# Faster start of the first token projection (its own bias row, earlier loads, fewer clock-filling matmuls) and a new order of the activation-engine work within a pipeline step

A Trainium2 kernel in raw Bass, reviewed for correctness before it was run.

## The reference

~~~python
import numpy as np
import jax
import jax.numpy as jnp
def _softmax(x, axis=-1):
    return jax.nn.softmax(x, axis=axis)
def _gelu(x):
    return jax.nn.gelu(x, approximate=True)
def _silu(x):
    return jax.nn.silu(x)
def _sigmoid(x):
    return jax.nn.sigmoid(x)
def _layernorm(x, axis=-1, eps=1e-05):
    m = jnp.mean(x, axis=axis, keepdims=True)
    v = jnp.var(x, axis=axis, keepdims=True)
    return (x - m) / jnp.sqrt(v + eps)
def _scatter_add(tgt, idx, src, axis=0):
    return tgt.at[idx].add(src)
def _segment_sum(src, seg, n):
    return jax.ops.segment_sum(src, seg, n)
kernel_name = 'mk_audio_tower_d1_tok_audfeat512_r4_70044e'
def setup_inputs(seed: int=0):
    np.random.seed(seed)
    _w = jnp.asarray
    def _rec_inputs():
        import jax
        import jax.numpy as jnp
        _rk = jax.random.key(seed)
        x = 7.22013e-05 + 1.00017 * jax.random.normal(jax.random.fold_in(_rk, 1), (32, 750, 8), jnp.float32)
        return x
    x = _rec_inputs()
    def _L0_tok_setup():
        import jax, jax.numpy as jnp
        import numpy as np
        PATCH_LENGTH = 16
        STRIDE = 8
        D_MODEL = 128
        N_FEATURES = 8
        key = jax.random.key(seed)
        kx, kw, kb = jax.random.split(key, 3)
        x = jax.random.normal(kx, (64, 1024, N_FEATURES), dtype=jnp.float32)
        in_dim = PATCH_LENGTH * N_FEATURES
        bound = 1.0 / np.sqrt(in_dim)
        W = jax.random.uniform(kw, (in_dim, D_MODEL), dtype=jnp.float32, minval=-bound, maxval=bound)
        b = jax.random.uniform(kb, (D_MODEL,), dtype=jnp.float32, minval=-bound, maxval=bound)
        return {'x': x, 'W': W, 'b': b}
    _L0_tok_all = _L0_tok_setup()
    _L0_tok_in = {k: v for k, v in _L0_tok_all.items() if k in ('W', 'b')}
    del _L0_tok_all
    def _L0_attn_setup():
        import jax, jax.numpy as jnp
        import numpy as np
        S_DIM = 128
        E_DIM = 256
        SQRT_S = 128.0 ** 0.5
        EPS = 1e-05
        def _rope(x):
            S = x.shape[1]
            half = x.shape[-1] // 2
            pos = jnp.arange(S, dtype=jnp.float32)
            inv_freq = 10000.0 ** (jnp.arange(half, dtype=jnp.float32) / half)
            sinus = pos[:, None, None] * inv_freq[None, None, :]
            sin, cos = (jnp.sin(sinus), jnp.cos(sinus))
            x1, x2 = (x[..., :half], x[..., half:])
            return jnp.concatenate([x1 * cos - x2 * sin, x2 * cos + x1 * sin], axis=-1)
        key = jax.random.key(seed)
        ks = jax.random.split(key, 8)
        B, S, H = (64, 128, 128)
        uv_dim = 2 * E_DIM + S_DIM
        lim = (6.0 / (H + uv_dim)) ** 0.5
        return {'x': jax.random.normal(ks[0], (B, S, H), dtype=jnp.float32), 'ln_g': jnp.ones((1,), dtype=jnp.float32), 'uv_w': jax.random.uniform(ks[1], (uv_dim, H), minval=-lim, maxval=lim, dtype=jnp.float32), 'uv_b': jnp.zeros((uv_dim,), dtype=jnp.float32), 'gamma': jax.random.uniform(ks[2], (2, S_DIM), dtype=jnp.float32), 'beta': jax.random.uniform(ks[3], (2, S_DIM), dtype=jnp.float32), 'w_bias': jax.random.uniform(ks[4], (2 * S - 1,), dtype=jnp.float32), 'o_w': jax.random.normal(ks[5], (H, E_DIM), dtype=jnp.float32) * 0.02, 'o_b': jnp.zeros((H,), dtype=jnp.float32)}
    _L0_attn_all = _L0_attn_setup()
    _L0_attn_in = {k: v for k, v in _L0_attn_all.items() if k in ('ln_g', 'uv_w', 'uv_b', 'gamma', 'beta', 'w_bias', 'o_w', 'o_b')}
    del _L0_attn_all
    def _L0_ffn_setup():
        import jax, jax.numpy as jnp
        import numpy as np
        FP8_MAX = 448.0
        K, N = (128, 128)
        key = jax.random.key(seed)
        kx, kw = jax.random.split(key)
        x = jax.random.normal(kx, (8, 2048, K), dtype=jnp.float32)
        weight = jax.random.normal(kw, (K, N), dtype=jnp.float32) * 0.02
        return {'x': x, 'weight': weight}
    _L0_ffn_all = _L0_ffn_setup()
    _L0_ffn_in = {k: v for k, v in _L0_ffn_all.items() if k in ('weight',)}
    del _L0_ffn_all
    return {'x': x, 'L0_tok_W': _L0_tok_in['W'], 'L0_tok_b': _L0_tok_in['b'], 'L0_attn_ln_g': _L0_attn_in['ln_g'], 'L0_attn_uv_w': _L0_attn_in['uv_w'], 'L0_attn_uv_b': _L0_attn_in['uv_b'], 'L0_attn_gamma': _L0_attn_in['gamma'], 'L0_attn_beta': _L0_attn_in['beta'], 'L0_attn_w_bias': _L0_attn_in['w_bias'], 'L0_attn_o_w': _L0_attn_in['o_w'], 'L0_attn_o_b': _L0_attn_in['o_b'], 'L0_ffn_weight': _L0_ffn_in['weight']}
def reference(x, L0_tok_W, L0_tok_b, L0_attn_ln_g, L0_attn_uv_w, L0_attn_uv_b, L0_attn_gamma, L0_attn_beta, L0_attn_w_bias, L0_attn_o_w, L0_attn_o_b, L0_ffn_weight):
    import jax
    import jax.numpy as jnp
    def _L0_tok_ref(x, W, b):
        import jax, jax.numpy as jnp
        import numpy as np
        PATCH_LENGTH = 16
        STRIDE = 8
        D_MODEL = 128
        N_FEATURES = 8
        B, L, C = x.shape
        n_patches = (L - PATCH_LENGTH) // STRIDE + 1
        starts = jnp.arange(n_patches) * STRIDE
        idx = starts[:, None] + jnp.arange(PATCH_LENGTH)[None, :]
        patches = x[:, idx, :]
        patches = patches.reshape(B, n_patches, PATCH_LENGTH * C)
        out = jnp.einsum('bnk,kd->bnd', patches, W) + b
        return out
    def _L0_attn_ref(x, ln_g, uv_w, uv_b, gamma, beta, w_bias, o_w, o_b):
        import jax, jax.numpy as jnp
        import numpy as np
        S_DIM = 128
        E_DIM = 256
        SQRT_S = 128.0 ** 0.5
        EPS = 1e-05
        def _rope(x):
            S = x.shape[1]
            half = x.shape[-1] // 2
            pos = jnp.arange(S, dtype=jnp.float32)
            inv_freq = 10000.0 ** (jnp.arange(half, dtype=jnp.float32) / half)
            sinus = pos[:, None, None] * inv_freq[None, None, :]
            sin, cos = (jnp.sin(sinus), jnp.cos(sinus))
            x1, x2 = (x[..., :half], x[..., half:])
            return jnp.concatenate([x1 * cos - x2 * sin, x2 * cos + x1 * sin], axis=-1)
        B, S, H = x.shape
        norm = jnp.linalg.norm(x, axis=-1, keepdims=True) * H ** (-0.5)
        xn = x / jnp.maximum(norm, EPS) * ln_g
        act = jax.nn.silu(xn @ uv_w.T + uv_b)
        u = act[..., :E_DIM]
        v = act[..., E_DIM:2 * E_DIM]
        base = act[..., 2 * E_DIM:]
        base = base[:, :, None, :] * gamma + beta
        base = _rope(base)
        q, k = (base[:, :, 0, :], base[:, :, 1, :])
        qk = jnp.einsum('bsd,btd->bst', q, k)
        idx = jnp.arange(S)[None, :] - jnp.arange(S)[:, None] + (S - 1)
        qk = qk + w_bias[idx]
        kernel = jnp.square(jax.nn.relu(qk / SQRT_S))
        out = u * jnp.einsum('bst,bte->bse', kernel, v)
        out = out @ o_w.T + o_b
        return out + x
    def _L0_ffn_ref(x, weight):
        import jax, jax.numpy as jnp
        import numpy as np
        FP8_MAX = 448.0
        K, N = (128, 128)
        B, S, _ = x.shape
        x2d = x.reshape(-1, K)
        x_amax = jnp.max(jnp.abs(x2d))
        x_scale = FP8_MAX / jnp.maximum(x_amax, 1e-12)
        x_fp8 = jnp.clip(x2d * x_scale, -FP8_MAX, FP8_MAX).astype(jnp.float8_e4m3fn)
        w_amax = jnp.max(jnp.abs(weight))
        w_scale = FP8_MAX / jnp.maximum(w_amax, 1e-12)
        w_fp8 = jnp.clip(weight.T * w_scale, -FP8_MAX, FP8_MAX).astype(jnp.float8_e4m3fn)
        res = jnp.matmul(x_fp8.astype(jnp.float32), w_fp8.astype(jnp.float32).T)
        out = res * (1.0 / x_scale * (1.0 / w_scale))
        return out.reshape(B, S, N).astype(x.dtype)
    h = _L0_tok_ref(x, L0_tok_W, L0_tok_b)
    h = h + _L0_attn_ref(_layernorm(h, axis=-1), L0_attn_ln_g, L0_attn_uv_w, L0_attn_uv_b, L0_attn_gamma, L0_attn_beta, L0_attn_w_bias, L0_attn_o_w, L0_attn_o_b)
    h = h + _L0_ffn_ref(_layernorm(h, axis=-1), L0_ffn_weight)
    return h
_drawn_inputs = setup_inputs
def setup_inputs(seed=0):
    import zlib
    import numpy as np
    out = dict(_drawn_inputs(seed))
    spreads = {'L0_attn_uv_b': (0.0, 0.1), 'L0_attn_o_b': (0.0, 0.1)}
    factors = {'L0_attn_w_bias': 8.0}
    for name, (base, spread) in spreads.items():
        noise = np.random.default_rng([zlib.crc32(name.encode()), seed]).standard_normal(out[name].shape)
        drawn = base * np.exp(spread * noise) if base else spread * noise
        out[name] = jnp.asarray(drawn.astype(out[name].dtype))
    for name, factor in factors.items():
        out[name] = (out[name] * factor).astype(out[name].dtype)
    return out
~~~

## The kernel before

This version passed the check below.

Parts that the change does not touch are left out, as marked.

~~~python
import numpy as np
import concourse.bass as bass
import concourse.mybir as mybir
from concourse.alu_op_type import AluOpType as ALU
from contextlib import ExitStack
F32 = mybir.dt.float32
F32R = mybir.dt.float32r
BF16 = mybir.dt.bfloat16
I32 = mybir.dt.int32
ACT = mybir.ActivationFunctionType
AX = mybir.AxisListType.X
SEQS, FRAMES, CHANNELS = 32, 750, 8
PATCH, STRIDE = 16, 8
S = (FRAMES - PATCH) // STRIDE + 1
D = 128
E = 256
GB = 4
G = SEQS // GB
T = GB * S
TILE = (0, 128, T - 128)
NT = len(TILE)
REPEAT = 2 * 128 - TILE[2]
EPS = 1e-5
FP8_MAX = 448.0
EXPONENT_BITS = 0x7F800000
LEAST_EXPONENT = 2.0 ** -6
ROUNDER = 1.5 * 2.0 ** 20
ROUND_LEAST = ROUNDER * LEAST_EXPONENT
BY_ACT = 2
(C_BU0, C_BU1, C_BBASE, C_GQ, C_GK, C_BQ, C_BK, C_GQS, C_GKS, C_BQS, C_BKS, C_LNG) = range(12)
NCOL = 12
R_B, R_OB, R_VB, NROW = 0, D, 2 * D, 2 * D + E
FILL = (7, 2, 12, 6, 6)
FOLD = 32
K_ID, K_COS, K_SIN, NCONST = 0, D, D + S, D + 2 * S
def build(nc, patches, tok_w, uv_t, o_t, ffn_w, cols, rows, bias_t, consts, out):
    ctx = ExitStack()
    with ctx:
        def sb(name, shape, dt=F32):
            return ctx.enter_context(nc.sbuf_tensor(name, shape, dt))
        def sem(name):
            return ctx.enter_context(nc.semaphore(name))
        wtok = sb("wtok", [D, D])
        wuv = sb("wuv", [D, 2 * E + D])
        wuvh, wuvl = sb("wuvh", [D, 2 * E + D], F32R), sb("wuvl", [D, 2 * E + D], F32R)
        wo = sb("wo", [128, 2, D])
        wffn = sb("wffn", [D, D])
        col = sb("col", [128, NCOL])
        con = sb("con", [128, NCONST])
        biasT = sb("biasT", [S, S])
        rowf = sb("rowf", [FOLD, NROW // FOLD])
        rowp = sb("rowp", [FOLD, 2, NROW // FOLD], F32R)
        row2 = sb("row2", [2, NROW], F32R)
        ones2 = sb("ones2", [2, 128], F32R)
        zeros = sb("zeros", [128, 512], BF16)
        tq = sb("tq", [128, S])
        tk = sb("tk", [128, S])
        expo = sb("expo", [128, 2 * NT])
        warm = sb("warm", [128, 2])
        least = sb("least", [128, 1])
        ident = con[:, K_ID:K_ID + 128]
        xT = [sb(f"xT{p}", [D, T]) for p in (0, 1)]
        xn = [sb(f"xn{p}", [128, NT, D]) for p in (0, 1)]
        xnTh = [sb(f"xnTh{p}", [D, T], F32R) for p in (0, 1)]
        xnTl = [sb(f"xnTl{p}", [D, T], F32R) for p in (0, 1)]
        base = [sb(f"base{p}", [D, T]) for p in (0, 1)]
        bswp = [sb(f"bswp{p}", [D, T]) for p in (0, 1)]
        pcos = [sb(f"pcos{p}", [D, T]) for p in (0, 1)]
        psin = [sb(f"psin{p}", [D, T]) for p in (0, 1)]
        qT = [sb(f"qT{p}", [D, T]) for p in (0, 1)]
        kT = [sb(f"kT{p}", [D, T]) for p in (0, 1)]
        uT = [sb(f"uT{p}", [128, 2, T]) for p in (0, 1)]
        vv = [sb(f"vv{p}", [S, GB, E]) for p in (0, 1)]
        kern = [sb(f"kern{p}", [S, T]) for p in (0, 1)]
        prod = [sb(f"prod{p}", [128, 2, T]) for p in (0, 1)]
        yn = [sb(f"yn{p}", [128, NT, D]) for p in (0, 1)]
        ssum = sb("ssum", [S, T])
        hcur = [sb(f"hcur{p}", [128, NT * D]) for p in (0, 1)]
        bn1, bn2 = sb("bn1", [128, NT, 6]), sb("bn2", [128, NT, 6])
        mv1, mv2 = sb("mv1", [128, NT, 2]), sb("mv2", [128, NT, 2])
        guard = sb("guard", [128, NT])
        powin1, powin2 = sb("powin1", [128, 2 * NT]), sb("powin2", [128, NT])
        rr1, rr2 = sb("rr1", [128, 2 * NT]), sb("rr2", [128, NT])
        nmr2 = sb("nmr2", [128, NT])
        ra1 = [sb(f"ra1{p}", [128, NT]) for p in (0, 1)]
        nmra = [sb(f"nmra{p}", [128, NT]) for p in (0, 1)]
        rxg = sb("rxg", [128, NT])
        nmrx = sb("nmrx", [128, NT])
        h2 = sb("h2", [128, G * NT * D])
        yT = sb("yT", [D, G * T])
        amax = sb("amax", [128, G + 1])
        wmag = sb("wmag", [128, 8])
        xmag = sb("xmag", [128, 8])
        wexp = sb("wexp", [128, D], I32)
        wrnd = sb("wrnd", [128, 3, D])
        wq = sb("wq", [128, D], BF16)
        expn = [sb(f"expn{p}", [128, 2 * T], I32) for p in (0, 1)]
        magic = [sb(f"magic{p}", [128, 2 * T]) for p in (0, 1)]
        summed = [sb(f"summed{p}", [128, 2 * T]) for p in (0, 1)]
        yq = [sb(f"yq{p}", [128, 2 * T], BF16) for p in (0, 1)]
        zz = [sb(f"zz{p}", [128, NT * D]) for p in (0, 1)]
        bank = [ctx.enter_context(nc.psum_tensor(f"bank{i}", [128, 512], F32)) for i in range(8)]
        h_ps, tr_ps, ring, kv_ps, so_ps = (bank[0], bank[4]), bank[1], bank[2:4], bank[5:7], bank[7]
        ffn_ps = [ring, kv_ps]
        x_in = [sem(f"x_in{p}") for p in (0, 1)]
        tokw_in, uv_in, wo_in = sem("tokw_in"), sem("uv_in"), sem("wo_in")
        row_in, col_in, con_in, bias_in, ffnw_in = (sem(n) for n in ("row_in", "col_in", "con_in", "bias_in", "ffnw_in"))
        swapped = [sem(f"swapped{p}") for p in (0, 1)]
        setup, rows_ready, ropes_ready, wq_ready = sem("setup"), sem("rows_ready"), sem("ropes_ready"), sem("wq_ready")
        expo_ready, ones_ready, parts_ready = sem("expo_ready"), sem("ones_ready"), sem("parts_ready")
        wexp_ready = sem("wexp_ready")
        pow0_ready, resid_ready = sem("pow0_ready"), sem("resid_ready")
        zeros_ready, rest_ready, sum1_ready = sem("zeros_ready"), sem("rest_ready"), sem("sum1_ready")
        warm_ready, wuvh_ready, wuvl_ready = sem("warm_ready"), sem("wuvh_ready"), sem("wuvl_ready")
        wmax_part, wmax_all, xmax_part, xmax_all = (sem(n) for n in ("wmax_part", "wmax_all", "xmax_part", "xmax_all"))
        h_ready, xt_ready, ring_ready, qk_ready, kv_ready, o_ready, yt_ready, ffn_ready = (
            sem(n) for n in ("h_ready", "xt_ready", "ring_ready", "qk_ready", "kv_ready", "o_ready", "yt_ready", "ffn_ready"))
        res_ready, xn_ready, xnT_ready, silu_done, yT_ready, xs_ready, z_ready = (
            sem(n) for n in ("res_ready", "xn_ready", "xnT_ready", "silu_done", "yT_ready", "xs_ready",
                             "z_ready"))
        cos_ready, p_ready, pow1_ready, pow2_ready, kern_ready, yn_ready, out_ready = (
            sem(n) for n in ("cos_ready", "p_ready", "pow1_ready", "pow2_ready", "kern_ready", "yn_ready", "out_ready"))
        (raw1, mean1, guard1, powin1_ready, gain_ready, scale_ready, raw2, mean2, powin2_ready, offset2_ready,
         prod_ready, half_ready, rope_ready, h2_ready, h2_kept, sum_ready, low_ready, q_exp, q_magic, q_sum, yq_ready, scales_ready,
         out_scale_ready) = (
            sem(n) for n in ("raw1", "mean1", "guard1", "powin1_ready", "gain_ready", "scale_ready", "raw2", "mean2",
                             "powin2_ready", "offset2_ready", "prod_ready", "half_ready", "rope_ready", "h2_ready",
                             "h2_kept", "sum_ready", "low_ready", "q_exp", "q_magic", "q_sum", "yq_ready",
                             "scales_ready", "out_scale_ready"))
        amax_ready, last_ready = sem("amax_ready"), sem("last_ready")
        out_done = sem("out_done")
        block = ctx.enter_context(nc.Block())
        class Group:
            def __init__(self, half, c):
                self.half, self.c = half, c
                self.par = c % 2
                self.n = 2 * half + c
                self.pair = half + c // 2
            def __add__(self, d):
                return Group(self.half, self.c + d)
            def there(self):
                return not isinstance(self.n, int) or 0 <= self.n < G
            def first(self):
                return isinstance(self.n, int) and self.n == 0
            def last(self):
                return isinstance(self.n, int) and self.n == G - 1
        def wait(eng, s, value):
            if not isinstance(value, int) or value > 0:
                eng.wait_ge(s, value)
        def wait_apart(eng, s, value, passed, count):
            if not isinstance(value, int):
                eng.wait_ge(passed, count)
            wait(eng, s, value)
        FIRST, LOOP_FROM, LOOP_TO, LAST = -3, 1, 5, G
        def steps(eng, step):
            for k in range(FIRST, LOOP_FROM):
                step(Group(0, k))
            with eng.Fori(0, (LOOP_TO - LOOP_FROM) // 2) as i:
                step(Group(i, LOOP_FROM))
                step(Group(i, LOOP_FROM + 1))
            for k in range(LOOP_TO, LAST + 1):
                step(Group(0, k))
        def scores_bank(g):
            return h_ps[0] if g.last() else so_ps
        def store_tiles(eng, n):
            rows_of = h2[:, bass.ts(n, NT * D)].rearrange("p (j d) -> p j d", j=NT)
            eng.dma_start(out[n * T:n * T + 256, :].rearrange("(j p) d -> p j d", p=128),
                          rows_of[:, 0:2, :]).then_inc(out_done, 16)
        def store_ends(eng, q):
            rows_of = h2[:, bass.ts(q, 2 * NT * D)].rearrange("p (g j d) -> p g j d", g=2, j=NT)
            to = out[bass.ts(q, 2 * T), :].rearrange("(g t) d -> g t d", g=2)
            eng.dma_start(to[:, 256:T, :].rearrange("g t d -> t g d"), rows_of[REPEAT:128, :, 2, :]).then_inc(out_done, 16)
        def per_batch(ap, b):
            return ap[:, b * S:(b + 1) * S]
        def by_seq(ap):
            return ap.rearrange("p (b s) -> p b s", b=GB)
        def every_seq(ap, n=128):
            return ap.unsqueeze(1).to_broadcast([n, GB, S])
        @block.sync
        def _(sp):
            def load_x(g):
                sp.dma_start(xT[g.par][:, :], patches[:, bass.ts(g.n, T)]).then_inc(x_in[g.par], 16)
            sp.dma_start(rowf[:, :], rows).then_inc(row_in, 16)
            load_x(Group(0, 0))
            sp.dma_start(wuv[:, :], uv_t).then_inc(uv_in, 16)
            sp.dma_start(con[:, :], consts).then_inc(con_in, 16)
            load_x(Group(0, 1))
            sp.dma_start(col[:, :], cols).then_inc(col_in, 16)
            sp.dma_start(biasT[:, :], bias_t).then_inc(bias_in, 16)
            sp.dma_start(wo[:, :, :], o_t.rearrange("(c p) d -> p c d", p=128)).then_inc(wo_in, 16)
            sp.dma_start(wffn[:, :], ffn_w).then_inc(ffnw_in, 16)
            def step(k):
                g = k + 3
                if g.there() and g.c >= 2:
                    wait(sp, h_ready, g.n - 1)
                    load_x(g)
                g = k + 1
                if g.there():
                    wait(sp, silu_done, 5 * g.n + 1)
                    for lo, hi in ((0, 64), (64, 0)):
                        sp.dma_start(bswp[g.par][lo:lo + 64, :], base[g.par][hi:hi + 64, :]).then_inc(swapped[g.par], 16)
            steps(sp, step)
            for n in range(G - 2):
                sp.wait_ge(out_ready, n + 1)
                store_tiles(sp, n)
                if n % 2 == 1:
                    store_ends(sp, n // 2)
            sp.wait_ge(out_done, 3 * 16 * (G // 2))
        @block.tensor
        def _(pe):
            mm = nc.tensor.matmul
            def ring_use(g, j):
                wait(pe, silu_done, 5 * g.n + j - 1)
                return ring[(g.c + j) % 2]
            def split_product(to, w, x, first, last):
                mm(to, w[0], x[0], start=first, stop=False)
                mm(to, w[1], x[0], start=False, stop=False)
                return mm(to, w[0], x[1], start=False, stop=last)
            def project_features(g, j, lo):
                ps = ring_use(g, j)
                w = wuvh[:, lo:lo + 128], wuvl[:, lo:lo + 128]
                split_product(ps[:, 0:T], w, (xnTh[g.par][:, :], xnTl[g.par][:, :]), True, True).then_inc(ring_ready, 1)
            def keep_clock(bank_, times):
                for _ in range(times):
                    mm(bank_[:, :], zeros[:, 0:128], zeros[:, :], start=True, stop=True)
            pe.wait_ge(zeros_ready, 1)
            keep_clock(kv_ps[1], FILL[0])
            def scores(g):
                if g.there():
                    if not g.last():
                        wait(pe, h2_ready, g.n)
                    else:
                        pe.wait_ge(res_ready, G)
                    wait(pe, rope_ready, 2 * (g.n + 1))
                    for b in range(GB):
                        last = mm(per_batch(scores_bank(g)[0:S, :], b), per_batch(kT[g.par], b), per_batch(qT[g.par], b),
                                  start=True, stop=True)
                    last.then_inc(qk_ready, 1)
            def step(k):
                g = k + 1
                if g.there():
                    if g.c == 0:
                        pe.wait_ge(wuvl_ready, 1)
                    wait(pe, low_ready, g.n + 1)
                    project_features(g, 0, 2 * E)
                g = k + 3
                if g.there():
                    wait(pe, x_in[g.par], 16 * (g.pair + 1))
                    if g.c == 0:
                        pe.wait_ge(tokw_in, 16)
                    wait(pe, res_ready, g.n - 1)
                    ps = h_ps[g.par]
                    for j, t0 in enumerate(TILE):
                        mm(ps[:, j * D:(j + 1) * D], xT[g.par][:, t0:t0 + 128], wtok[:, :], start=(j == 0), stop=False)
                    if g.c == 0:
                        keep_clock(kv_ps[1], FILL[1])
                        pe.wait_ge(ones_ready, 1)
                        pe.wait_ge(rows_ready, 2 * 16)
                    mm(ps[:, 0:NT * D].rearrange("p (j d) -> p j d", j=NT), ones2[:, :],
                       row2[:, R_B:R_B + D].unsqueeze(1).to_broadcast([2, NT, D]),
                       start=False, stop=True).then_inc(h_ready, 1)
                if not k.last():
                    scores(k)
                g = k + 1
                if g.there():
                    for half in range(2):
                        ps = ring_use(g, 1 + half)
                        mm(ps[0:S, :].rearrange("p (b e) -> p b e", b=2), ones2[:, 0:S],
                           row2[:, R_VB:R_VB + E].unsqueeze(1).to_broadcast([2, 2, E]), start=True, stop=False)
                        for b2 in range(2):
                            b = 2 * half + b2
                            x = per_batch(xnTh[g.par], b), per_batch(xnTl[g.par], b)
                            last = split_product(ps[0:S, b2 * E:(b2 + 1) * E], x, (wuvh[:, E:2 * E], wuvl[:, E:2 * E]),
                                                 False, b2 == 1)
                        last.then_inc(ring_ready, 1)
                g = k + 2
                if g.there():
                    if g.c == 0:
                        keep_clock(kv_ps[1], FILL[2])
                        pe.wait_ge(con_in, 16)
                    wait(pe, xn_ready, g.n + 1)
                    for j, t0 in enumerate(TILE):
                        last = nc.tensor.transpose(tr_ps[:, t0:t0 + 128], xn[g.par][:, j, :], ident)
                    last.then_inc(xt_ready, 1)
                    if g.c == 0:
                        keep_clock(kv_ps[1], FILL[4])
                g = k
                if g.there():
                    wait(pe, silu_done, 5 * g.n + 3)
                    wait(pe, prod_ready, 2 * g.n)
                    wait(pe, kern_ready, g.n + 1)
                    for c in range(2):
                        for b in range(GB):
                            last = mm(per_batch(kv_ps[c], b), vv[g.par][:, b, c * 128:(c + 1) * 128],
                                      per_batch(kern[g.par], b), start=True, stop=True)
                        last.then_inc(kv_ready, 1)
                g = k + 1
                if g.there():
                    for c in range(2):
                        project_features(g, 3 + c, c * 128)
                if g.last():
                    scores(g)
                g = k
                if g.there():
                    if g.c == 0:
                        pe.wait_ge(wo_in, 16)
                    wait(pe, kern_ready, g.n + 1)
                    if g.last():
                        pe.wait_ge(h2_ready, G - 1)
                    mm(so_ps[:, 0:NT * D].rearrange("p (j d) -> p j d", j=NT), ones2[:, :],
                       row2[:, R_OB:R_OB + D].unsqueeze(1).to_broadcast([2, NT, D]), start=True, stop=False)
                    for c in range(2):
                        wait(pe, prod_ready, 2 * g.n + c + 1)
                        for j, t0 in enumerate(TILE):
                            last = mm(so_ps[:, j * D:(j + 1) * D], prod[g.par][:, c, t0:t0 + 128], wo[:, c, :],
                                      start=False, stop=(j == NT - 1 and c == 1))
                    last.then_inc(o_ready, 1)
                g = k + -1
                if g.there():
                    wait(pe, yn_ready, g.n + 1)
                    if (g + 3).there():
                        wait(pe, low_ready, g.n + 4)
                    else:
                        wait(pe, low_ready, G)
                        wait(pe, yT_ready, g.n)
                    for j, t0 in enumerate(TILE):
                        last = nc.tensor.transpose(tr_ps[:, t0:t0 + 128], yn[g.par][:, j, :], ident)
                    last.then_inc(yt_ready, 1)
            steps(pe, step)
            pe.wait_ge(wq_ready, 1)
            for q in range(G // 2):
                wait(pe, z_ready, 2 * (q - 1))
                pe.wait_ge(yq_ready, q + 1)
                for g in range(2):
                    if g == 1 and q == G // 2 - 1:
                        pe.wait_ge(yq_ready, q + 2)
                    for j, t0 in enumerate(TILE):
                        last = mm(ffn_ps[q % 2][g][:, j * D:(j + 1) * D], yq[q % 2][:, g * T + t0:g * T + t0 + 128],
                                  wq[:, :], start=True, stop=True)
                    last.then_inc(ffn_ready, 1)
        @block.scalar
        def _(act):
            run = nc.scalar.activation
            act.dma_start(wtok[:, :], tok_w).then_inc(tokw_in, 16)
            act.wait_ge(warm_ready, 1)
            run(warm[:, 1:2], warm[:, 0:1], ACT.Silu)
            act.wait_ge(uv_in, 16)
            run(wuvh[:, :], wuv[:, :], ACT.Copy).then_inc(wuvh_ready, 1)
            def silu(g, j, to, src, **kw):
                wait(act, ring_ready, 5 * g.n + j + 1)
                run(to, src, ACT.Silu, **kw).then_inc(silu_done, 1)
            def step(k):
                g = k + 1
                if g.there():
                    if g.c == 0:
                        act.wait_ge(col_in, 16)
                    wait(act, p_ready, g.n - 1)
                    silu(g, 0, base[g.par][:, :], ring[g.c % 2][:, 0:T], bias=col[:, C_BBASE:C_BBASE + 1])
                g = k + 2
                if g.there():
                    wait(act, scale_ready, g.n + 1)
                    wait(act, xt_ready, g.n - 1)
                    for j in range(NT):
                        last = run(xn[g.par][:, j, :], h_ps[g.par][:, j * D:(j + 1) * D], ACT.Identity,
                                   scale=rxg[:, j:j + 1], bias=nmrx[:, j:j + 1])
                    last.then_inc(xn_ready, 1)
                g = k + -1
                if g.there() and (g + 2).there():
                    wait(act, h2_ready, g.n + 1)
                    run(h2[:, bass.ts(g.n, NT * D)], hcur[g.par][:, :], ACT.Copy).then_inc(h2_kept, 1)
                g = k + 1
                if g.there():
                    wait(act, kv_ready, 2 * (g.n - 1))
                    for half in range(2):
                        silu(g, 1 + half, vv[g.par][:, 2 * half:2 * half + 2, :],
                             ring[(g.c + 1 + half) % 2][0:S, :].rearrange("p (b e) -> p b e", b=2))
                g = k + 2
                if g.there():
                    wait(act, xt_ready, g.n + 1)
                    run(xnTh[g.par][:, :], tr_ps[:, 0:T], ACT.Copy).then_inc(xnT_ready, 1)
                g = k + 2
                if g.there():
                    wait(act, resid_ready, g.n + 1)
                    for j in range(NT):
                        last = run(h2[:, bass.ds(g.n * (NT * D) + j * D, D)], h_ps[g.par][:, j * D:(j + 1) * D],
                                   ACT.Identity, scale=ra1[g.par][:, j:j + 1], bias=nmra[g.par][:, j:j + 1])
                    last.then_inc(res_ready, 1)
                g = k + 1
                if g.there():
                    wait(act, prod_ready, 2 * (g.n - 1))
                    for c in range(2):
                        silu(g, 3 + c, uT[g.par][:, c, :], ring[(g.c + 3 + c) % 2][:, 0:T],
                             bias=col[:, C_BU0 + c:C_BU0 + c + 1])
                g = k + -1
                if g.there():
                    wait(act, yt_ready, g.n + 1)
                    run(yT[:, bass.ts(g.n, T)], tr_ps[:, 0:T], ACT.Copy).then_inc(yT_ready, 1)
            steps(act, step)
            act.wait_ge(yT_ready, G)
            act.wait_ge(scales_ready, 1)
            def scale_in(q):
                y = yT[:, bass.ts(q, 2 * T)]
                run(y, y, ACT.Copy, scale=xmag[:, 2:3]).then_inc(xs_ready, 1)
            def scale_out(q):
                for g in range(2):
                    n = 2 * q + g
                    act.wait_ge(ffn_ready, n + 1)
                    wait(act, out_ready, n - 1)
                    run(zz[g][:, :], ffn_ps[q % 2][g][:, 0:NT * D], ACT.Copy, scale=xmag[:, 4:5]).then_inc(z_ready, 1)
            def rounder(q):
                act.wait_ge(q_exp, q + 1)
                run(magic[q % 2][:, :], expn[q % 2][:, :].bitcast(F32), ACT.Relu, scale=ROUNDER,
                    bias=least[:, :]).then_inc(rest_ready, 1)
            for q in range(G // 2):
                scale_in(q)
            act.wait_ge(out_scale_ready, 1)
            act.wait_ge(yq_ready, 1)
            rounder(2)
            scale_out(0)
            act.wait_ge(yq_ready, 2)
            rounder(3)
            scale_out(1)
            scale_out(2)
            for n in (G - 2, G - 1):
                act.wait_ge(last_ready, n - (G - 2) + 1)
                store_tiles(act, n)
            store_ends(act, G // 2 - 1)
        @block.gpsimd
        def _(pool):
# ... lines 430 to 432 left out
            for i in range(2):
                pool.dma_start(row2[i:i + 1, :], rowp[:, i, :]).then_inc(rows_ready, 16)
            pool.wait_ge(expo_ready, 1)
            pool.wait_ge(wuvh_ready, 1)
            nc.gpsimd.tensor_tensor(wuvl[:, :], wuv[:, :], wuvh[:, :].bitcast(F32), ALU.subtract).then_inc(wuvl_ready, 1)
            pool.wait_ge(con_in, 16)
            def step(k):
# ... lines 440 to 446 left out
                if g.there():
                    wait(pool, powin2_ready, g.n + 1)
                    if not (g + 1).there():
                        pool.wait_ge(yn_ready, G - 1)
                    nc.gpsimd.tensor_tensor(rr2[:, :], powin2[:, :], expo[:, 0:NT], ALU.pow).then_inc(pow2_ready, 1)
# ... lines 452 to 456 left out
                g = k + -1
                if g.there() and k.there():
                    wait_apart(pool, offset2_ready, g.n + 1, con_in, 16)
                    for j in range(NT):
# ... lines 461 to 464 left out
                if g.there():
                    wait(pool, powin1_ready, g.n + 1)
                    if g.c == 0:
                        nc.gpsimd.tensor_tensor(rr1[:, NT:], powin1[:, NT:], expo[:, NT:], ALU.pow).then_inc(pow0_ready, 1)
                        nc.gpsimd.tensor_tensor(rr1[:, 0:NT], powin1[:, 0:NT], expo[:, 0:NT], ALU.pow).then_inc(pow1_ready, 1)
                    else:
                        nc.gpsimd.tensor_tensor(rr1[:, :], powin1[:, :], expo[:, :], ALU.pow).then_inc(pow1_ready, 1)
                if isinstance(k.n, int) and k.n == 0:
                    pool.wait_ge(wmax_part, 1)
                    nc.gpsimd.partition_all_reduce(wmag[:, 1:2], wmag[:, 0:1], 128,
# ... lines 475 to 486 left out
        def _(dve):
# ... lines 488 to 493 left out
            v.memset(zeros[:, :], 0.0).then_inc(zeros_ready, 1)
            v.memset(ones2[:, :].bitcast(F32), 1.0).then_inc(ones_ready, 1)
            dve.wait_ge(row_in, 16)
            link(v.tensor_copy(rowp[:, 0, :], rowf[:, :]))
# ... lines 498 to 500 left out
            def ropes_of_beta():
                dve.wait_ge(col_in, 16)
                for t, b, bs in ((tq, C_BQ, C_BQS), (tk, C_BK, C_BKS)):
                    link(v.tensor_scalar(t[:, :], con[:, K_COS:K_COS + S], col[:, b:b + 1], None, ALU.mult))
                    link(v.scalar_tensor_tensor(t[:, :], con[:, K_SIN:K_SIN + S], col[:, bs:bs + 1], t[:, :],
                                                ALU.mult, ALU.add))
            def weight_maximum():
                dve.wait_ge(ffnw_in, 16)
                v.tensor_reduce(wmag[:, 0:1], wffn[:, :], AX, ALU.max, apply_absolute_value=True).then_inc(wmax_part, 1)
            def weight_scale():
                dve.wait_ge(wmax_all, 1)
# ... lines 512 to 515 left out
            def scale_weight():
                link(v.tensor_scalar(wrnd[:, 0, :], wffn[:, :], wmag[:, 2:3], FP8_MAX, ALU.mult, ALU.min))
                v.tensor_scalar(wexp[:, :], wrnd[:, 0, :].bitcast(I32), EXPONENT_BITS, None,
                                ALU.bitwise_and).then_inc(wexp_ready, 1)
            def quantise_weight():
                dve.wait_ge(wexp_ready, 1)
                link(v.tensor_scalar(wrnd[:, 1, :], wexp[:, :].bitcast(F32), LEAST_EXPONENT, ROUNDER, ALU.max, ALU.mult))
                link(v.tensor_tensor(wrnd[:, 2, :], wrnd[:, 0, :], wrnd[:, 1, :], ALU.add))
# ... lines 524 to 527 left out
            def gate(g, c):
                if g.there():
                    wait(dve, silu_done, 5 * g.n + 5)
                    wait(dve, kv_ready, 2 * g.n + c + 1)
                    v.scalar_tensor_tensor(prod[g.par][:, c, :], kv_ps[c][:, 0:T], 1.0 / D, uT[g.par][:, c, :],
                                           ALU.mult, ALU.mult).then_inc(prod_ready, 1)
            def rotate(g, c):
                if g.there():
                    wait(dve, cos_ready, g.n + 1)
                    to, t, gg = ((qT, tq, C_GQ), (kT, tk, C_GK))[c]
                    v.scalar_tensor_tensor(by_seq(to[g.par][:, :]), by_seq(pcos[g.par][:, :]), col[:, gg:gg + 1],
                                           every_seq(t[:, :]), ALU.mult, ALU.add).then_inc(half_ready, 1)
            def rotate_rest(g):
                if g.there():
                    wait(dve, p_ready, g.n + 1)
                    for c, (to, gs) in enumerate(((qT, C_GQS), (kT, C_GKS))):
                        wait(dve, half_ready, 2 * g.n + c + 1)
                        v.scalar_tensor_tensor(to[g.par][:, :], psin[g.par][:, :], col[:, gs:gs + 1],
                                               to[g.par][:, :], ALU.mult, ALU.add).then_inc(rope_ready, 1)
            def join(g):
                if g.there():
                    if not (g + 1).there():
                        wait(dve, res_ready, g.n + 1)
                    wait(dve, o_ready, g.n + 1)
                    v.tensor_tensor(hcur[g.par][:, :], so_ps[:, 0:NT * D], h2[:, bass.ts(g.n, NT * D)],
# ... lines 553 to 569 left out
            def second_offset(g):
                if g.there():
                    wait(dve, pow2_ready, g.n + 1)
                    v.scalar_tensor_tensor(nmr2[:, :], mv2[:, :, 0], -1.0, rr2[:, :],
                                           ALU.mult, ALU.mult).then_inc(offset2_ready, 1)
                    if not (g + 1).there():
                        wait(dve, offset2_ready, g.n + 1)
                        for j in range(NT):
# ... lines 578 to 580 left out
            def largest(g):
                if g.there():
                    wait(dve, yn_ready, g.n + 1)
                    v.tensor_reduce(amax[:, bass.ds(g.n, 1)], yn[g.par][:, :, :].rearrange("p j d -> p (j d)"), AX,
                                    ALU.max, apply_absolute_value=True).then_inc(amax_ready, 1)
            def scores_with_bias(g):
                if g.there():
# ... lines 588 to 597 left out
            def step(k):
# ... lines 599 to 604 left out
                if g.there():
# ... lines 606 to 608 left out
                    if g.c == 0:
                        dve.wait_ge(pow0_ready, 1)
                    else:
                        wait(dve, pow1_ready, g.n + 1)
                    v.tensor_scalar(rxg[:, :], rr1[:, NT:], col[:, C_LNG:C_LNG + 1], None, ALU.mult).then_inc(gain_ready, 1)
                    if g.c > 0:
                        residual_gain(g, mean)
# ... lines 616 to 623 left out
                second_means(k + -1)
                if not k.last():
                    scores_with_bias(k)
                second_variances(k + -1)
                if not k.last():
                    relu_squared(k)
                if not k.there():
                    largest(k + -3)
                    largest(k + -2)
                g = k + 3
                if g.there():
                    wait(dve, h_ready, g.n + 1)
                    for j in range(NT):
                        last = v.bn_stats(bn1[:, j, :], h_ps[g.par][:, j * D:(j + 1) * D])
                    last.then_inc(raw1, 1)
                    wait_apart(dve, raw1, g.n + 1, con_in, 16)
# ... lines 640 to 647 left out
                    v.tensor_tensor(powin1[:, NT:], mv1[:, :, 1], guard[:, :], ALU.max).then_inc(powin1_ready, 1)
                if isinstance(k.n, int) and k.n == LOOP_TO:
                    weight_scale()
                if (k + 1).last():
# ... lines 652 to 655 left out
                elif k.last():
                    gate(k, 1)
                    quantise_weight()
                    second_offset(k + -1)
                else:
                    second_offset(k + -1)
                    for c in range(2):
# ... lines 663 to 670 left out
                if (k + 1).last():
                    gate(k, 1)
                elif not k.last():
                    largest(k + -1)
                if isinstance(k.n, int) and k.n == -3:
                    ropes_of_beta()
                if isinstance(k.n, int) and k.n == -1:
                    weight_maximum()
            steps(dve, step)
# ... lines 680 to 695 left out
            def sums(q):
                if q < BY_ACT:
                    dve.wait_ge(q_magic, q + 1)
                    lacks = 0.0
                else:
                    dve.wait_ge(rest_ready, q - BY_ACT + 1)
                    lacks = ROUND_LEAST
                v.scalar_tensor_tensor(summed[q % 2][:, :], magic[q % 2][:, :], lacks, yT[:, bass.ts(q, 2 * T)],
                                       ALU.add, ALU.add).then_inc(q_sum, 1)
            def differences(q, lo, hi):
                lacks = 0.0 if q < BY_ACT else ROUND_LEAST
                v.scalar_tensor_tensor(yq[q % 2][:, lo:hi], summed[q % 2][:, lo:hi], lacks, magic[q % 2][:, lo:hi],
                                       ALU.subtract, ALU.subtract).then_inc(yq_ready, 1)
# ... lines 709 to 743 left out
def kernel(x, L0_tok_W, L0_tok_b, L0_attn_ln_g, L0_attn_uv_w, L0_attn_uv_b, L0_attn_gamma, L0_attn_beta,
# ... lines 745 to 757 left out
    arrays = {
# ... lines 759 to 763 left out
        "cols": np.stack(vectors, axis=1),
        "rows": row.reshape(FOLD, NROW // FOLD),
        "bias_t": w_bias[toeplitz],
        "consts": shape_constants(),
    }
    arrays = {k: np.ascontiguousarray(t) for k, t in arrays.items()}
    nc = bacc.Bacc("TRN2", target_bir_lowering=False, num_devices=1)
    args = [nc.dram_tensor(k, t.shape, F32, kind="ExternalInput").ap() for k, t in arrays.items()]
    out = nc.dram_tensor("out", (SEQS * S, D), F32, kind="ExternalOutput").ap()
# ... lines 773 to 776 left out
~~~

## The change

The first group's token projection should no longer wait for the bias row to be split in two and copied into `row2`. It takes the bias from a small fp32 row `row1` loaded straight from DRAM, puts it into PSUM first, and accumulates the token products on top once `wtok` and the first `xT` arrive. The filler matmuls are retuned to the shorter start, and `xT` for group 0 is loaded before `rowf`. On the scalar engine the two `uT` activations now run before the residual scaling, so the ring banks and the gate are served sooner.

~~~diff
--- before.py
+++ after.py
@@ -29,9 +29,9 @@
 BY_ACT = 2
 (C_BU0, C_BU1, C_BBASE, C_GQ, C_GK, C_BQ, C_BK, C_GQS, C_GKS, C_BQS, C_BKS, C_LNG) = range(12)
 NCOL = 12
 R_B, R_OB, R_VB, NROW = 0, D, 2 * D, 2 * D + E
-FILL = (7, 2, 12, 6, 6)
+FILL = (4, 8, 6)
 FOLD = 32
 K_ID, K_COS, K_SIN, NCONST = 0, D, D + S, D + 2 * S
 def build(nc, patches, tok_w, uv_t, o_t, ffn_w, cols, rows, bias_t, consts, out):
     ctx = ExitStack()
@@ -50,8 +50,9 @@
         biasT = sb("biasT", [S, S])
         rowf = sb("rowf", [FOLD, NROW // FOLD])
         rowp = sb("rowp", [FOLD, 2, NROW // FOLD], F32R)
         row2 = sb("row2", [2, NROW], F32R)
+        row1 = sb("row1", [1, D])
         ones2 = sb("ones2", [2, 128], F32R)
         zeros = sb("zeros", [128, 512], BF16)
         tq = sb("tq", [128, S])
         tk = sb("tk", [128, S])
@@ -107,9 +108,9 @@
         row_in, col_in, con_in, bias_in, ffnw_in = (sem(n) for n in ("row_in", "col_in", "con_in", "bias_in", "ffnw_in"))
         swapped = [sem(f"swapped{p}") for p in (0, 1)]
         setup, rows_ready, ropes_ready, wq_ready = sem("setup"), sem("rows_ready"), sem("ropes_ready"), sem("wq_ready")
         expo_ready, ones_ready, parts_ready = sem("expo_ready"), sem("ones_ready"), sem("parts_ready")
-        wexp_ready = sem("wexp_ready")
+        wexp_ready, row1_in = sem("wexp_ready"), sem("row1_in")
         pow0_ready, resid_ready = sem("pow0_ready"), sem("resid_ready")
         zeros_ready, rest_ready, sum1_ready = sem("zeros_ready"), sem("rest_ready"), sem("sum1_ready")
         warm_ready, wuvh_ready, wuvl_ready = sem("warm_ready"), sem("wuvh_ready"), sem("wuvl_ready")
         wmax_part, wmax_all, xmax_part, xmax_all = (sem(n) for n in ("wmax_part", "wmax_all", "xmax_part", "xmax_all"))
@@ -179,10 +180,10 @@
         @block.sync
         def _(sp):
             def load_x(g):
                 sp.dma_start(xT[g.par][:, :], patches[:, bass.ts(g.n, T)]).then_inc(x_in[g.par], 16)
+            load_x(Group(0, 0))
             sp.dma_start(rowf[:, :], rows).then_inc(row_in, 16)
-            load_x(Group(0, 0))
             sp.dma_start(wuv[:, :], uv_t).then_inc(uv_in, 16)
             sp.dma_start(con[:, :], consts).then_inc(con_in, 16)
             load_x(Group(0, 1))
             sp.dma_start(col[:, :], cols).then_inc(col_in, 16)
@@ -244,22 +245,28 @@
                     wait(pe, low_ready, g.n + 1)
                     project_features(g, 0, 2 * E)
                 g = k + 3
                 if g.there():
+                    ps = h_ps[g.par]
+                    wait(pe, res_ready, g.n - 1)
+                    to = ps[:, 0:NT * D].rearrange("p (j d) -> p j d", j=NT)
+                    if g.first():
+                        pe.wait_ge(ones_ready, 1)
+                        pe.wait_ge(row1_in, 16)
+                        mm(to, ones2[0:1, :].bitcast(F32), row1[:, :].unsqueeze(1).to_broadcast([1, NT, D]),
+                           start=True, stop=False)
+                        pe.wait_ge(tokw_in, 16)
                     wait(pe, x_in[g.par], 16 * (g.pair + 1))
-                    if g.c == 0:
-                        pe.wait_ge(tokw_in, 16)
-                    wait(pe, res_ready, g.n - 1)
-                    ps = h_ps[g.par]
                     for j, t0 in enumerate(TILE):
-                        mm(ps[:, j * D:(j + 1) * D], xT[g.par][:, t0:t0 + 128], wtok[:, :], start=(j == 0), stop=False)
-                    if g.c == 0:
-                        keep_clock(kv_ps[1], FILL[1])
-                        pe.wait_ge(ones_ready, 1)
-                        pe.wait_ge(rows_ready, 2 * 16)
-                    mm(ps[:, 0:NT * D].rearrange("p (j d) -> p j d", j=NT), ones2[:, :],
-                       row2[:, R_B:R_B + D].unsqueeze(1).to_broadcast([2, NT, D]),
-                       start=False, stop=True).then_inc(h_ready, 1)
+                        last = mm(ps[:, j * D:(j + 1) * D], xT[g.par][:, t0:t0 + 128], wtok[:, :],
+                                  start=(j == 0 and not g.first()), stop=(g.first() and j == NT - 1))
+                    if g.first():
+                        last.then_inc(h_ready, 1)
+                    else:
+                        if g.c == 1:
+                            pe.wait_ge(rows_ready, 2 * 16)
+                        mm(to, ones2[:, :], row2[:, R_B:R_B + D].unsqueeze(1).to_broadcast([2, NT, D]),
+                           start=False, stop=True).then_inc(h_ready, 1)
                 if not k.last():
                     scores(k)
                 g = k + 1
                 if g.there():
@@ -275,16 +282,16 @@
                         last.then_inc(ring_ready, 1)
                 g = k + 2
                 if g.there():
                     if g.c == 0:
-                        keep_clock(kv_ps[1], FILL[2])
+                        keep_clock(kv_ps[1], FILL[1])
                         pe.wait_ge(con_in, 16)
                     wait(pe, xn_ready, g.n + 1)
                     for j, t0 in enumerate(TILE):
                         last = nc.tensor.transpose(tr_ps[:, t0:t0 + 128], xn[g.par][:, j, :], ident)
                     last.then_inc(xt_ready, 1)
                     if g.c == 0:
-                        keep_clock(kv_ps[1], FILL[4])
+                        keep_clock(kv_ps[1], FILL[2])
                 g = k
                 if g.there():
                     wait(pe, silu_done, 5 * g.n + 3)
                     wait(pe, prod_ready, 2 * g.n)
@@ -340,8 +347,9 @@
                     last.then_inc(ffn_ready, 1)
         @block.scalar
         def _(act):
             run = nc.scalar.activation
+            act.dma_start(row1[:, :], rows[0:D * FOLD // NROW, :].rearrange("a b -> (a b)").unsqueeze(0)).then_inc(row1_in, 16)
             act.dma_start(wtok[:, :], tok_w).then_inc(tokw_in, 16)
             act.wait_ge(warm_ready, 1)
             run(warm[:, 1:2], warm[:, 0:1], ACT.Silu)
             act.wait_ge(uv_in, 16)
@@ -377,21 +385,21 @@
                 g = k + 2
                 if g.there():
                     wait(act, xt_ready, g.n + 1)
                     run(xnTh[g.par][:, :], tr_ps[:, 0:T], ACT.Copy).then_inc(xnT_ready, 1)
+                g = k + 1
+                if g.there():
+                    wait(act, prod_ready, 2 * (g.n - 1))
+                    for c in range(2):
+                        silu(g, 3 + c, uT[g.par][:, c, :], ring[(g.c + 3 + c) % 2][:, 0:T],
+                             bias=col[:, C_BU0 + c:C_BU0 + c + 1])
                 g = k + 2
                 if g.there():
                     wait(act, resid_ready, g.n + 1)
                     for j in range(NT):
                         last = run(h2[:, bass.ds(g.n * (NT * D) + j * D, D)], h_ps[g.par][:, j * D:(j + 1) * D],
                                    ACT.Identity, scale=ra1[g.par][:, j:j + 1], bias=nmra[g.par][:, j:j + 1])
                     last.then_inc(res_ready, 1)
-                g = k + 1
-                if g.there():
-                    wait(act, prod_ready, 2 * (g.n - 1))
-                    for c in range(2):
-                        silu(g, 3 + c, uT[g.par][:, c, :], ring[(g.c + 3 + c) % 2][:, 0:T],
-                             bias=col[:, C_BU0 + c:C_BU0 + c + 1])
                 g = k + -1
                 if g.there():
                     wait(act, yt_ready, g.n + 1)
                     run(yT[:, bass.ts(g.n, T)], tr_ps[:, 0:T], ACT.Copy).then_inc(yT_ready, 1)
~~~

## The check

The check is the build for the chip, then a run in the instruction-level simulator with its race detector on. The run must end, and the outputs must be finite and agree with the reference within bounds. The ways it can end:

A. it passes
B. a data race: two accesses to the same memory (SBUF, PSUM or DRAM) that nothing orders, a PSUM bank conflict among them
C. a semaphore race: a wait that different increments can meet, or an increment or clear that is not ordered with a wait and can change what the wait sees
D. deadlock or hang: instructions wait on each other for ever, whether the build finds the cycle, the simulator stops, or the run times out
E. NaN or inf turns up in an output or on the way
F. wrong values: finite, but they differ from the reference by more than the check allows
G. a read of memory that was never written or still holds another tile's data, or an access out of bounds
H. the build refuses the kernel: no space, an operand or instruction that the hardware rules do not allow, or a check of the builder such as low-precision accumulation
I. the chip stops the program with an error

## The review, before the run

Sizes: S = 92, T = 368, NT = 3, G = 8. PE and ACT are shown in full. Parts of Pool and DVE are not.

**New row load.** `D * FOLD // NROW` = 128·32/512 = 8, so `rows[0:8, :]` is 8×16 = 128 contiguous floats. These are elements 0 to 127 of the row, which is `R_B:R_B + D`. Source and destination are both [1, 128] fp32. `row1_in` has one DMA and one wait for 16. Both DMAs that touch `rows` only read it. `row1` adds 512 bytes per partition to roughly 130 KiB.

**Group 0 accumulation.** The bias matmul has `start=True` over all 384 columns, so it clears the bank's bits and writes every column. The three token matmuls have `start=False` and add. Only j = 2 carries `stop`. The `so_ps` group already uses that shape: row first, one `stop` at the end. The operands are `ones2[0:1, :].bitcast(F32)` and fp32 `row1`, both on partition 0 with K = 1, so the types match. PE waits `ones_ready`, `row1_in`, `tokw_in` and `x_in` before the respective reads. `h_ready` rises once per group: on the last token matmul for group 0, on the bias matmul for the others.

**Groups 1 to 7.** These keep the old form. `rows_ready` is now waited at `g.c == 1`, which is PE step -2. The first read of `R_VB` in `row2` is in step -1, so nothing reads it early. In the Fori, `k + 3` has c = 4 or 5, and `first()` is False for a symbolic n. The flags therefore stay plain booleans and no setup wait repeats.

**FILL.** Indices 0, 1 and 2 are used and the tuple has three entries. All uses are in the PE block, which is shown. The fillers write `kv_ps[1]` before PE's own first use of it in step 0.

**ACT reorder: deadlock.** This deserves the least trust.
- In step k, ACT now waits for `ring_ready` 5(k+1)+5 before it raises `res_ready` to k+3.
- PE raises that `ring_ready` late in step k. Before it PE needs `xn_ready` k+3 (ACT, earlier in step k), `kern_ready` k+1, `prod_ready` 2k and `silu_done` of the same group.
- PE's token matmul in step k waits `res_ready` k+2, which ACT gives in step k-1. None of these needs the residual of step k.
- DVE's `bn_stats` in step k needs `h_ready` k+4, so it also needs only `res_ready` k+2.
- Start: step -2 has no silu, so `res_ready` = 1 arrives as before. Step -1 runs silu 3 and 4 of group 0, then residual 1; PE's token 2 needs only 1.
- End: residual 7 falls in ACT step 5. PE's `pe.wait_ge(res_ready, G)` is in step 6.

**ACT reorder: lost orderings.** `silu_done` for group k+1 no longer implies residual k+2.
- `h_ps[par]`: token g+2 waits `res_ready` g+1 explicitly. The last scores, which use `h_ps[0]`, wait for G.
- `ra1`/`nmra[par]`: DVE rewrites them for g+2 only after `bn_stats` and the power for g+2. Those follow `h_ready` g+3, and so `res_ready` g+1.
- `h2` read by `join(g)`: `o_ready` follows PE waits of `res_ready` g+2 for g ≤ 4. For g = 5 the wait for 6 covers it, and for g = 6 and 7 the wait for G does.
- `xnTh`, `tr_ps`: `xnT_ready` and `xn_ready` keep their places in ACT's order.
- `uT`: silu still waits `prod_ready` 2(g-1). The order of silu calls is the same, so the ring parity and counts 5g+j hold.

**SP reorder.** `load_x(Group(0, 0))` and `rowf` have separate semaphores and destinations.

**Numerics.** Group 0's bias is added first, in fp32 instead of two f32r parts. Only last-bit rounding changes.

**Remaining doubt.** A hidden DVE or Pool wait could rely on the old order. The builder could also dislike the 1-D rearrange followed by `unsqueeze(0)`.

Chances: A 91%, B 3%, C 1%, D 2%, E 0.5%, F 1%, G 0.5%, H 1%, I 0%.

Forecast: A.

## The result

The version passed the check.

## Which parts matter

Each of these was run through the same check:

- the change without its part at lines 183 to 261 (from `sp.dma_start(rowf[:, :], rows).then_inc(row_in, 16)`) of the kernel before: failed with a semaphore race ("SemaphoreRace: The program ends on core 0 but no engine of the core is ordered after these semaphore increments. Wait for each on core 0 before the program ends (a plain Pool drain also waits for Pool's own DMAs): /   semaphore $120 row1_in: Activation (I-690) (incremented it to 16)")
- the change without its part at lines 286 to 344 (from `keep_clock(kv_ps[1], FILL[4])`) of the kernel before: was refused by the build ("IndexError: tuple index out of range /   line 210, in build: @block.tensor /   line 336, in _: steps(pe, step)")

## Why

The version passed. Three parts carry the risk: the reorder on the scalar engine, the new group 0 accumulation, and the new semaphore.

**The reorder and deadlock.** In step k, ACT now runs `silu(g, 3 + c, ...)` of group k+1 before the residual of group k+2.
- These activations wait for `ring_ready` from PE's `project_features(g, 3 + c, c * 128)`.
- Ahead of that line in PE's step k stands the token part, with `wait(pe, res_ready, g.n - 1)` and g = k+3. That is a count of k+2, and ACT reaches it with the residual of group k+1 in step k-1. PE's token part therefore needs nothing from the residual that moved.
- PE's transposes also come first, with `wait(pe, xn_ready, g.n + 1)`. ACT's `xn` code still stands above the moved activations.

A slip that would hang (not run): moving the two activations above the `xn` code. ACT would wait there for a projection. PE would stand earlier in its own code, at the transposes, waiting for the `xn_ready` that ACT had yet to give.

**The reorder and reuse.** `silu_done` of group k+1 no longer implies the residual of group k+2.
- The next writer of `h_ps[g.par]` is the token part of group g+2. It waits for `res_ready` g+1, so the residual has already read the bank.
- The last scores use `h_ps[0]` behind `pe.wait_ge(res_ready, G)`.
- Joins read `h2` after `o_ready`, and PE has passed a sufficient `res_ready` wait before it raises that.

**Group 0's accumulation.** The bias matmul has `start=True` over all 384 columns. The token matmuls follow with `start=(j == 0 and not g.first())`, which is False for group 0, so they add. Had `start=(j == 0)` stayed, the first token matmul would have cleared the bits of the whole bank. All three tiles would then overwrite the bias, and group 0 would lose it with no error from the chip (not run). This follows the zero region described in the Trainium skill's page "PSUM — Partial Sum Buffer".

**The row.** `D * FOLD // NROW` is 8, and 8 rows of 16 floats are elements 0 to 127, the range `R_B:R_B + D`. The wait for `rows_ready`, which stood at group 0 before, is now at `g.c == 1`, in step -2. The `R_VB` read comes in step -1.

**The semaphore.** The run without the part at lines 183 to 261 decides one point. `row1_in` was then incremented on ACT with no wait on any engine, and the check reported "The program ends on core 0 but no engine of the core is ordered after these semaphore increments". `pe.wait_ge(row1_in, 16)` therefore does two jobs: it orders the read of `row1` and it closes the semaphore.

**The tuple.** `FILL` shrank from five entries to three. Without the part at lines 286 to 344, `FILL[4]` remained and the build stopped with "IndexError: tuple index out of range". The renumbered uses have to go with the shorter tuple.

**Not settled.** Neither run with a part left out isolates the ACT reorder or the accumulation flags. The first stopped at an unwaited semaphore and the second at an index. For those two places the evidence is the full pass and the argument above. Some Vector and Pool lines that feed `kern_ready`, `resid_ready` and `low_ready` are left out of the listing.

## On a chip

The pass shows values and ordering in the simulator; it does not show that the start is faster. The Trainium skill's page "TensorE: Matmul & The Clock Gate" says that the clock gate follows a free-running window of about 3.4 µs and varies from run to run, so whether `FILL = (4, 8, 6)` keeps the array warm needs a run on a chip. The group 0 order rests on the bit rules that the PSUM page reports as measured on trn2; this kernel's own behaviour on a chip is not shown.

## The review in hindsight

The review forecast A, and the result agrees. The deciding step was the count in its deadlock section: "PE's token matmul in step k waits `res_ready` k+2, which ACT gives in step k-1". With `xn_ready` still raised ahead of the moved activations, that rules out a cycle through those two PE waits. Its second list was as useful: it asked what the old order had implied and found explicit PE waits that cover `h_ps` and `h2`, and a chain of signals back to such a wait for the `ra1` pair.

It also counted `row1_in` as one DMA and one wait for 16, and `FILL` as three entries with three uses. The two runs with a part left out failed at exactly those two pairings.

One step is thinner than it reads. "None of these needs the residual of step k" also covers `kern_ready` and `prod_ready`, whose Vector side the review followed only through `bn_stats`. Part of that code is left out of the listing, and the review named a hidden wait among its remaining doubts.

## What to carry to other kernels

When work moves later on one engine, list what each later signal of that engine used to imply, and find an explicit wait for every buffer that relied on it. Then check that no producer the moved-up work waits for stands, in its own code order, behind a wait on the work that moved down. Give each new DMA semaphore a wait, since a DMA's increment that no engine of the core is ordered after when the program ends fails the check by itself, and change every index together with a shortened tuple. When a bias goes first into a PSUM group with the start flag, no later matmul into the same bank and 32-partition quadrants may carry that flag, up to and including the group's last one.
